# A change to a kernel

A Trainium2 kernel in raw Bass for eight cores. Each change is traced through the code before it is run; then its result is given, and at the end why.

## The inputs

From the reference program:

~~~python
kernel_name = 'mk_prb_d1_jaxref_r8_a3f553'
~~~

The reference program's inputs, by name, type and shape, before any split over the cores:

~~~text
L0_attn_hidden_states: float32 [2, 2048, 128]
L0_attn_Wqkv: float32 [128, 384]
L0_attn_bqkv: float32 [384]
L0_attn_Wout: float32 [128, 128]
L0_attn_bout: float32 [128]
L0_ffn_Wqkv: float32 [6, 128, 3072]
L0_ffn_q_scale: float32 [6, 64]
L0_ffn_k_scale: float32 [6, 64]
L0_ffn_Wo: float32 [6, 1024, 128]
L0_ffn_ln_g: float32 [6, 128]
L0_ffn_ln_b: float32 [6, 128]
L0_ffn_W1: float32 [6, 128, 682]
L0_ffn_b1: float32 [6, 682]
L0_ffn_W2: float32 [6, 341, 128]
L0_ffn_b2: float32 [6, 128]
~~~

## The kernel

This version passes the check below. Parts that the changes do not touch are left out, as marked.

~~~python
import math
from collections import namedtuple
from contextlib import ExitStack
import numpy as np
import concourse.bass as bass
from concourse import mybir
P = 128
BATCH, SEQ, D = 2, 2048, 128
DEPTH, HEADS, DH = 6, 16, 64
INNER = HEADS * DH
WIN = 32
WINS = P // WIN
HALF = DH // 2
# ... lines 14 to 17 left out
NH, NDH, NM = 16, 8, 64
NL = SEQ // NM
PINV_ITERS = 6
PAIRS = NH // 2
EPS = 1e-5
# ... lines 23 to 28 left out
LOCAL = HALO_TILES + SLAB_TILES
# ... lines 30 to 33 left out
LN_TILES = BT + LOCAL
CHUNK = 4 * P
CHUNKS = SEQ // CHUNK
UH = HEADS // 2
UW = UH * DH
UP = UH // 2
R_SCALE = 256.0
# ... lines 41 to 44 left out
C_IDENT = C_ROT + 4 * LOCAL * DH
# ... lines 46 to 64 left out
    half = np.arange(0, DH, 2, dtype=np.float32)
# ... lines 66 to 74 left out
    for k, tab in enumerate([cos * sc * QK_SCALE, sin * sc * QK_SCALE, cos / sc, sin / sc]):
# ... lines 76 to 91 left out
def after(eng, sem, n):
    if n >= 0:
        eng.wait_ge(sem, n + 1)
# ... lines 95 to 104 left out
def program(nc, hid, slab, a_wqkv, a_bqkv, a_wout, a_bout, wqkv, q_scale, k_scale, wo, ln_g, ln_b, w1, b1, w2, b2,
# ... lines 106 to 110 left out
    with ctx:
        def sb(name, shape, dt=fp32, scope=ctx):
            return scope.enter_context(nc.sbuf_tensor(name, shape, dt))
        def sem(name):
            return ctx.enter_context(nc.semaphore(name))
        psum = ctx.enter_context(nc.psum_tensor("psum", [P, 8 * 512], fp32))
        bank = [psum[:, i * 512:(i + 1) * 512] for i in range(8)]
# ... lines 118 to 121 left out
        ident = consts[:, C_IDENT:C_IDENT + P]
# ... lines 123 to 131 left out
        def rows(h):
            return slice(64 * h, 64 * h + 64)
# ... lines 134 to 137 left out
        wo_sb = sb("wo_sb", [P, HEADS // 2, D])
        tab = sb("tab", [P, 2, 4, LOCAL, DH])
        w_in = [sem("w_in0"), sem("w_in1")]
        wo_in, w1_in, w2_in = sem("wo_in"), sem("w1_in"), sem("w2_in")
        w_high, w_low, f_tab = (sem(n) for n in ("w_high", "w_low", "f_tab"))
# ... lines 143 to 149 stand in the diff
            sp.dma_start(w2_sb[:, 0:2, :], w2[layer, 0:2 * P, :].rearrange("(c p) n -> p c n", p=P)).then_inc(w2_in, 16)
            sp.dma_start(w2_sb[0:FROWS[2], 2, :], w2[layer, 2 * P:FF, :]).then_inc(w2_in, 16)
        def make_table(layer, k):
            for hf in range(2):
                dst, src = slice(hf * HALF, (hf + 1) * HALF), (hf + k) % 2
# ... lines 155 to 162 left out
        with ExitStack() as ny:
# ... lines 164 to 177 left out
            zb = sb("zb", [P, PAIRS, 2 * NDH], scope=ny)
# ... lines 179 to 183 left out
            with ExitStack() as scope:
                xtok = sb("xtok", [P, LN_TILES, D], scope=scope)
                stats = sb("stats0", [P, LN_TILES, 6], scope=scope)
                small = sb("small0", [P, 6, LN_TILES], scope=scope)
                xn = sb("xn0", [P, 2, 4, D], scope=scope)
# ... lines 189 to 191 left out
                STATS = 7
                x_first, x_zero, s_newton = sem("x_first"), sem("x_zero"), sem("s_newton")
                with nc.Block() as block:
# ... lines 195 to 242 left out
                    def _(dve):
                        mean, var, diff, r, sq = (small[:, k, :] for k in (0, 1, 2, 4, 5))
                        def moments(n):
                            first, end = BATCHES[n]
                            b, done = slice(first, end), STATS * n + end
# ... lines 248 to 357 left out
                    def _(pe):
# ... lines 359 to 375 left out
                        for n, (first, count) in enumerate(GROUPS):
# ... lines 377 to 383 left out
                            if n == len(GROUPS) - 1:
# ... lines 385 to 387 left out
                                for k in range(2):
                                    nc.tensor.matmul(bank[2 + 2 * k][:, 0:NM], aw[:, k * D:(k + 1) * D], xl[:, :], start=True, stop=True)\
                                        .then_inc(a_lp, 1)
                            step(lambda k: plain_unit(n - 1 - k) if 0 <= n - 1 - k < CHUNKS else None)
                        pe.wait_ge(s_put, len(GROUPS))
# ... lines 393 to 402 stand in the diff
                p3T = sb("p3T", [P, 2, CHUNK], scope=inner)
                nmx, nm2 = sb("nmx", [P, 2], scope=inner), sb("nm2", [P, 2, 2], scope=inner)
                sum3, sum1, rsum3 = (sb("sum3", [P, 2, 2], scope=inner), sb("sum1", [P, 2], scope=inner),
# ... lines 406 to 409 left out
                b_s, b_half, b_max, b_e, b_sum, b_rs, b_z, b_tr, b_u, b_zT, b_ztr, b_pick = (
                    sem(n) for n in ("b_s", "b_half", "b_max", "b_e", "b_sum", "b_rs", "b_z", "b_tr", "b_u", "b_zT", "b_ztr", "b_pick"))
                b_pT_act, b_pT_dve = sem("b_pT_act"), sem("b_pT_dve")
# ... lines 413 to 421 stand in the diff
                        s2 = bank[7][:, 0:PAIRS * NM].rearrange("p (n m) -> p n m", m=NM)
                        nc.vector.tensor_reduce(pick[:, :, :], ident.rearrange("p (g a c) -> p a c g", g=4, a=2), AX.X, ALU.add)\
# ... lines 424 to 426 left out
                        def landmarks_max():
                            dve.wait_ge(c_x, 1)
                            dve.wait_ge(c_s, 1)
                            nc.vector.tensor_reduce(m2[:, :], s2, AX.X, ALU.max).then_inc(c_x, 1)
                            dve.wait_ge(c_x, 2)
                            nc.vector.tensor_tensor(e2[:, :, :], s2, m2[:, :].unsqueeze(2).broadcast_to([P, PAIRS, NM]),
                                                    ALU.subtract).then_inc(c_x, 1)
                        def landmarks_norm():
                            dve.wait_ge(c_x, 4)
                            nc.vector.tensor_reduce(d2[:, :], e2[:, :, :], AX.X, ALU.add).then_inc(c_x, 1)
# ... lines 437 to 447 stand in the diff
                                after(dve, b_max, u.g - 2)
                                for h in range(2):
                                    after(dve, b_s, 2 * u.g + h)
                                    nc.vector.tensor_reduce(nm2[:, u.slot, h:h + 1], s3[h], AX.X, ALU.max, negate=True).then_inc(b_half, 1)
# ... lines 452 to 508 left out
                    def _(pe):
# ... lines 510 to 540 left out
                        def step(at):
# ... lines 542 to 566 left out
                            if u:
# ... lines 568 to 572 left out
                                products(u, 2)
# ... lines 574 to 597 stand in the diff
                            v = viT if it else x2T
                            for g in range(GR):
                                after(pe, i_v, n + g)
                                product(bank[2 * g], v, x2, g).then_inc(i_kv, 1)
                                product(bank[2 * g + 1], x2, v, g).then_inc(i_kvt, 1)
                            for g in range(GR):
                                after(pe, i_kvT, n + g)
                                after(pe, i_t1, n + g)
                                product(bank[2 * g], kvT, ti, g).then_inc(i_a, 1)
                            for g in range(GR):
                                after(pe, i_t2, n + g)
                                product(bank[2 * g], kvT, ti, g).then_inc(i_b, 1)
                            for g in range(GR):
                                after(pe, i_t3, n + g)
# ... lines 612 to 619 stand in the diff
                        for i in range(2, PIECES):
# ... lines 621 to 623 left out
                    def _(pool):
                        nc.gpsimd.memset(yp[:, :, :], 0.0).then_inc(y_zero, 1)
                        for i in range(PIECES):
# ... lines 627 to 630 left out
                            nc.gpsimd.tensor_tensor(wqkv_lo[:, 0, c], stage[:, i % 2, :], wqkv_hi[:, 0, c], ALU.subtract).then_inc(w_low, 1)
# ... lines 632 to 635 left out
                    def _(dve):
                        for it in range(PINV_ITERS):
                            n = GR * it
                            for k, (ready, done) in enumerate(((i_kv, i_t1), (i_a, i_t2), (i_b, i_t3))):
                                for g in range(GR):
# ... lines 641 to 647 stand in the diff
                        nc.vector.tensor_copy(yp[:, :, 0:2 * NDH], bank[0][:, 0:PAIRS * 2 * NDH].rearrange("p (n c) -> p n c", c=2 * NDH))
                    @block.scalar
# ... lines 650 to 656 stand in the diff
                                after(act, i_kvt, n + g)
                                nc.scalar.copy(kvT[:, g, :, :], lane(2 * g + 1)).then_inc(i_kvT, 1)
                            for g in range(GR):
                                after(act, i_vn, n + g)
                                nc.scalar.mul(viT[:, g, :, :], lane(2 * g + 1), 0.25).then_inc(i_v, 1)
        with ExitStack() as scope:
            def buf(name, shape, dt=fp32):
                return sb(name, shape, dt, scope)
            xs_hi, xs_lo = buf("xs_hi", [P, 2, P], part), buf("xs_lo", [P, 2, P], part)
# ... lines 666 to 685 stand in the diff
            hb = buf("hb", [P, FK, P])
            TABLE_AT = {1: (0,), 8: (1,), 9: (2, 3)}
            OWN_START = N_UNITS
            p1 = buf("p1", [P, 2, NH, NM])
            p1T = buf("p1T", [P, PAIRS, P])
            oTa = buf("oTa", [P, P])
# ... lines 692 to 704 stand in the diff
            den_done, rden_ready, p_ready = sem("den_done"), sem("rden_ready"), sem("p_ready")
            pT_mm, pT_ready, av_mm, oT_ready = (sem(n) for n in ("pT_mm", "pT_ready", "av_mm", "oT_ready"))
# ... lines 707 to 714 stand in the diff
            bA, bT, bS, bX, bO, bY, bF = bank[0:2], bank[2], bank[3], bank[4], bank[5], bank[6], bank[7]
            s1 = psum[:, 0:NH * NM].rearrange("p (h m) -> p h m", m=NM)
# ... lines 717 to 724 left out
            with nc.Block() as block:
                @block.sync
                def _(sp):
                    def step(at, own):
# ... lines 729 to 744 left out
                        if u and u.half == 1:
# ... lines 746 to 751 left out
                            for x in range(2):
                                tok, by_win = vtok[:, u.slot, x, :, :, :], v2[x * 64:x * 64 + 2 * WIN, u.slot, :, :, :, :]
                                sp.dma_start(by_win[WIN:2 * WIN, 0, :, :, :], tok[0:WIN, :, :, :]).then_inc(v2_ready[u.slot], 16)
                                for w in range(1, WINS):
                                    sp.dma_start(by_win[:, w, :, :, :], tok[(w - 1) * WIN:(w + 1) * WIN, :, :, :])\
                                        .then_inc(v2_ready[u.slot], 16)
                    pipeline(step)
                @block.gpsimd
                def _(pool):
                    nc.gpsimd.memset(vtok[:, 1, :, :, :, :], 0.0)
                    nc.gpsimd.memset(kb[:, :, :, P:P + WIN], 0.0).then_inc(init, 1)
                    def step(at, own):
                        t = own(1)
                        if t is not None:
                            after(pool, d_rd, t)
                            nc.gpsimd.tensor_tensor(p1[:, t % 2, :, :], p1[:, t % 2, :, :],
# ... lines 768 to 780 stand in the diff
                                s = u.g - 2 * FIRST[layer - 1]
                                c = slice((s - 2) * PIECE, (s - 1) * PIECE)
                                if 2 <= s <= PIECES + 1:
                                    pool.wait_ge(w_high, PIECES * layer + s - 1)
                                    nc.gpsimd.tensor_tensor(wqkv_lo[:, layer % 2, c], stage[:, s % 2, :], wqkv_hi[:, layer % 2, c],
                                                            ALU.subtract).then_inc(w_low, 1)
                                for k in TABLE_AT.get(s, ()):
                                    after(pool, k_used, final_unit(layer - 2))
# ... lines 789 to 800 stand in the diff
                            after(pool, v_mm, 2 * (u.n - 2) + 1)
                            nc.gpsimd.tensor_tensor(xs_lo[:, u.slot, :], xa[:, u.t * P:(u.t + 1) * P], xs_hi[:, u.slot, :],
                                                    ALU.subtract).then_inc(xs_low, 1)
                        u = at(2)
                        if u:
                            after(pool, rden_ready, u.g)
                            nc.gpsimd.tensor_tensor(e[:, u.half, :, :], e[:, u.half, :, :],
                                                    rden[:, u.half, :].unsqueeze(2).broadcast_to([P, UH, 2 * WIN]),
                                                    ALU.mult).then_inc(p_ready, 1)
                    pipeline(step)
                @block.scalar
                def _(act):
                    def step(at, own):
# ... lines 814 to 844 left out
                        if u:
                            after(act, sub_done, u.g)
# ... lines 847 to 859 stand in the diff
                            after(act, f2_val, u.n - 1)
                            nc.scalar.activation(xnT[:, :], bF[:, P:2 * P], ACT.Identity,
                                                 scale=par[:, u.layer, B_G:B_G + 1], bias=par[:, u.layer, B_B:B_B + 1]).then_inc(f2_xT, 1)
                        u = at(3)
# ... lines 864 to 872 stand in the diff
                            after(act, y_mm, u.n - 2)
                            nc.scalar.copy(oT[:, u.slot, u.half, :, :], bO[:, :].rearrange("p (c q) -> p c q", c=4)).then_inc(oT_ready, 1)
# ... lines 875 to 879 left out
                        if t is not None:
                            after(act, d_tr, t)
                            after(act, d_o, t - 1)
                            nc.scalar.copy(p1T[:, :, :], psum[:, 2 * 512:4 * 512].rearrange("p (n c) -> p n c", n=PAIRS)).then_inc(d_pT, 1)
# ... lines 884 to 920 left out
                        if u:
                            for layer in range(1, DEPTH):
                                s = u.g - 2 * FIRST[layer - 1]
                                c = slice((s - 1) * PIECE, s * PIECE)
                                if 1 <= s <= PIECES:
                                    act.wait_ge(w_in[(s - 1) % 2], 16 * (PIECES // 2 * layer + (s - 1) // 2 + 1))
                                    after(act, v_mm, final_unit(layer - 2))
                                    nc.scalar.copy(wqkv_hi[:, layer % 2, c], stage[:, (s - 1) % 2, :]).then_inc(w_high, 1)
                    pipeline(step)
                @block.vector
                def _(dve):
                    s_view = bS[:, :].rearrange("p (h c) -> p h c", c=2 * WIN)
                    def add_to_stream(source, t, done, scalar, op0):
                        for h in range(2):
                            dst = xa[rows(h), t * P + h:(t + 1) * P + h]
# ... lines 936 to 943 stand in the diff
                        if u and u.half == 1:
# ... lines 945 to 947 left out
                            else:
                                for h in range(2):
                                    dst = xa[rows(h), u.t * P + h:(u.t + 1) * P + h]
# ... lines 951 to 969 left out
                        if u:
                            after(dve, max_done, u.g)
                            after(dve, pT_mm, u.g - 2)
                            nc.vector.tensor_tensor(e[:, u.half, :, :], s_view, sm[:, u.half, :].unsqueeze(2).broadcast_to([P, UH, 2 * WIN]),
                                                    ALU.subtract).then_inc(sub_done, 1)
                        t = own(2)
                        if t is not None:
                            after(dve, d_y, t)
                            nc.vector.tensor_tensor(att[:, t, :], bS[:, 0:D], att[:, t, :], ALU.add).then_inc(d_add, 1)
                        t = own(0)
                        if t is not None:
# ... lines 981 to 983 left out
                            after(dve, d_max, t)
# ... lines 985 to 1005 stand in the diff
                        if v and v.half == 1:
                            after(dve, f2_y, v.n)
                            y2 = bY[:, P:2 * P]
                            if v.n < HALO_TILES:
                                add_to_stream(y2, v.t, f2_halo, earlier, ALU.mult)
                                dve.wait_ge(f2_halo, 2)
                                for h in range(2):
                                    dst = xa[rows(h), v.t * P + h:(v.t + 1) * P + h]
                                    last = nc.vector.tensor_scalar(dst, dst, par_halo[rows(h), :], None, ALU.add)
# ... lines 1015 to 1030 stand in the diff
                            after(dve, k_sq, u.g)
# ... lines 1032 to 1045 stand in the diff
                        t = own(0)
                        if t is not None:
                            after(dve, d_e, t)
                            after(dve, d_rd, t - 1)
                            nc.vector.tensor_reduce(d1[:, :], p1[:, t % 2, :, :], AX.X, ALU.add).then_inc(d_sum, 1)
# ... lines 1051 to 1087 stand in the diff
                def _(pe):
                    def project(u, out_bank, first, done):
# ... lines 1090 to 1092 left out
                        nc.tensor.matmul(out_bank, xs_lo[:, u.slot, :], wqkv_hi[:, lb, c], start=False, stop=True).then_inc(done, 1)
                    def up(u, dst, first, done):
# ... lines 1095 to 1099 left out
                        last.then_inc(done, 1)
                    def step(at, own):
                        u = at(2)
                        if u:
                            after(pe, qb_ready, u.g)
                            after(pe, kb_ready, u.g)
                            after(pe, sub_done, u.g - 1)
                            nc.tensor.matmul(bS[:, :], identb[:, :], mask[:, 0 if u.t == HALO_TILES else 1, :], start=True, stop=True)
# ... lines 1108 to 1116 stand in the diff
                            after(pe, v_raw, N_UNITS - 1)
                            after(pe, k_used, N_UNITS - 1)
# ... lines 1119 to 1124 left out
                        if t is not None:
                            after(pe, d_oT, t)
                            nc.tensor.matmul(bS[:, 0:D], oTa[:, :], awout[:, :], start=True, stop=True).then_inc(d_y, 1)
# ... lines 1128 to 1157 left out
                        if u:
# ... lines 1159 to 1162 left out
                            last.then_inc(qT_mm, 1)
                        u = at(8)
                        if u and u.half == 1:
# ... lines 1166 to 1171 left out
                                                        start=(k == 0), stop=(k == FK - 1))
# ... lines 1173 to 1192 stand in the diff
                            after(pe, kb_ready, N_UNITS - 1)
# ... lines 1194 to 1206 left out
                        if u:
                            after(pe, kn_ready, u.g)
                            after(pe, qb_ready, u.g)
                            for c in range(UP):
                                last = nc.tensor.transpose(bT[:, c * P:(c + 1) * P], qkn[:, 1, 2 * c:2 * c + 2, :].rearrange("p a d -> p (a d)"), ident)
# ... lines 1212 to 1218 stand in the diff
                                after(pe, f2_res, u.n - 2)
                            for c in range(4):
                                last = nc.tensor.matmul(bY[:, 0:P], wo_sb[:, u.half * 4 + c, :], oT[:, u.slot, u.half, c, :],
# ... lines 1222 to 1243 left out
            with nc.Block() as block:
# ... lines 1245 to 1252 left out
                def _(dve):
                    for h in range(2):
                        after(dve, fin_mm, h)
                        dst = att[:, :, 64 * h:64 * h + 64]
# ... lines 1257 to 1279 left out
        before = np.zeros((max(-start, 0), D), x.dtype)
# ... lines 1281 to 1294 left out
~~~

## The check

Each version is built for the chip and then run in the instruction-level simulator with its race detector on. The run must end, and the outputs must be finite and agree with the reference within bounds. A version can fail by a data race, a semaphore race, a deadlock, NaN or inf, wrong values, a read of memory that it has not written, or a refusal by the build. The simulator fills memory that was never written with NaN and refuses most reads of bytes that still belong to an earlier tile. The race detector takes semaphore waits and drains, with what follows from them, as order. Queue order serves between TensorE's matmuls and transposes, except in the row-tile case below; on another engine it does not order a compute instruction's write after an earlier compute instruction's read, whatever the distance. It also counts as data races, when nothing orders them, two engines on one PSUM bank and 32-partition quadrant, reads included; two matmuls from different row tiles of one tiling mode into one bank and quadrant; and two Pool instructions in which different Q7 cores both read or both write the same 16 partitions, the cores being counted from each operand's start partition. A wait on an engine's compute instruction covers its earlier compute instructions. Most reads of SBUF or PSUM bytes last written under another tensor's name are refused, padding included.

## Change 1, to the kernel above

~~~diff
--- before.py
+++ after.py
@@ -143,7 +143,9 @@
         def load_wqkv(sp, layer, i):
             sp.dma_start(stage[:, i % 2, :], wqkv[layer, :, i * PIECE:(i + 1) * PIECE]).then_inc(w_in[i % 2], 16)
         def load_wo(sp, layer):
-            sp.dma_start(wo_sb[:, :, :], wo[layer, :, :, :]).then_inc(wo_in, 16)
+            for x in range(2):
+                for h in range(2):
+                    sp.dma_start(wo_sb[rows(x), h:HEADS // 2:2, :], wo[layer, rows(h), x:HEADS // 2:2, :]).then_inc(wo_in, 16)
         def load_w1(sp, layer):
             sp.dma_start(w1_sb[:, layer % 2, :], w1[layer, :, :]).then_inc(w1_in, 16)
         def load_w2(sp, layer):
@@ -393,10 +395,10 @@
                         for k, c in enumerate(Q_PARTS):
                             nc.tensor.matmul(bank[k][:, 0:c.stop - c.start], aw[:, 0:D], xq[:, c], start=True, stop=True).then_inc(a_q, 1)
             GR, PER = 4, PAIRS // 4
-            x2 = sb("x2", [P, GR, PER, P], scope=ny)
+            x2 = sb("x2", [P, GR, PER, NM], scope=ny)
             e2 = sb("e2", [P, PAIRS, NM], scope=ny)
             m2, d2 = sb("m2", [P, PAIRS], scope=ny), sb("d2", [P, PAIRS], scope=ny)
-            idc = sb("idc", [P, 3, P], scope=ny)
+            idc = sb("idc", [P, 3, NM], scope=ny)
             c_s, c_x = sem("c_s"), sem("c_x")
             with ExitStack() as inner:
                 p3 = sb("p3", [P, 2, SEQ], scope=inner)
@@ -413,9 +415,9 @@
                 with nc.Block() as block:
                     @block.gpsimd
                     def _(pool):
-                        nc.gpsimd.memset(x2[:, :, :, :], 0.0)
                         for k, v in enumerate((7.0, 15.0, 13.0)):
-                            last = nc.gpsimd.tensor_scalar(idc[:, k, :], ident, v, None, ALU.mult)
+                            for h in range(2):
+                                last = nc.gpsimd.tensor_scalar(idc[rows(h), k, :], ident[rows(h), rows(h)], v, None, ALU.mult)
                         last.then_inc(c_x, 1)
                     @block.vector
                     def _(dve):
@@ -437,11 +439,8 @@
                             dve.wait_ge(c_x, 5)
                             nc.vector.reciprocal(m2[:, :], d2[:, :]).then_inc(c_x, 1)
                             dve.wait_ge(c_x, 6)
-                            x2f = x2[:, :, :, :].rearrange("p g j c -> p (g j) c")
-                            for h in range(2):
-                                nc.vector.tensor_tensor(x2f[rows(h), :, 64 * h:64 * h + 64], e2[rows(h), :, :],
-                                                        m2[rows(h), :].unsqueeze(2).broadcast_to([64, PAIRS, NM]),
-                                                        ALU.mult).then_inc(c_x, 1)
+                            nc.vector.tensor_tensor(x2[:, :, :, :].rearrange("p g j c -> p (g j) c"), e2[:, :, :],
+                                                    m2[:, :].unsqueeze(2).broadcast_to([P, PAIRS, NM]), ALU.mult).then_inc(c_x, 1)
                         def step(at):
                             u = at(0)
                             if u:
@@ -574,24 +573,27 @@
                                 products(u, 3)
                         run_steps(step, PAIRS, 2, plain_unit)
             with ExitStack() as inner:
-                x2T, viT, kvT, ti = (sb(n, [P, GR, PER, P], scope=inner) for n in ("x2T", "viT", "kvT", "ti"))
+                x2T, viT, kvT, ti = (sb(n, [P, GR, PER, NM], scope=inner) for n in ("x2T", "viT", "kvT", "ti"))
                 c_xT = sem("c_xT")
                 i_v, i_kv, i_kvt, i_kvT, i_t1, i_a, i_t2, i_b, i_t3, i_vn = (
                     sem(n) for n in ("i_v", "i_kv", "i_kvt", "i_kvT", "i_t1", "i_a", "i_t2", "i_b", "i_t3", "i_vn"))
                 y_mm_a, y_zero = sem("y_mm_a"), sem("y_zero")
                 with nc.Block() as block:
                     def lane(b):
-                        return bank[b][:, 0:PER * P].rearrange("p (j c) -> p j c", j=PER)
+                        return bank[b][:, 0:PER * NM].rearrange("p (j c) -> p j c", j=PER)
                     def product(out_bank, left_T, right, g):
                         for j in range(PER):
-                            last = nc.tensor.matmul(out_bank[:, j * P:(j + 1) * P], left_T[:, g, j, :], right[:, g, j, :],
-                                                    start=True, stop=True)
+                            for h in range(2):
+                                last = nc.tensor.matmul(out_bank[rows(h), j * NM:(j + 1) * NM], left_T[rows(h), g, j, :],
+                                                        right[rows(h), g, j, :], start=True, stop=True)
                         return last
                     @block.tensor
                     def _(pe):
                         for g in range(GR):
                             for j in range(PER):
-                                last = nc.tensor.transpose(bank[2 * g][:, j * P:(j + 1) * P], x2[:, g, j, :], ident)
+                                for h in range(2):
+                                    last = nc.tensor.matmul(bank[2 * g][rows(h), j * NM:(j + 1) * NM], x2[rows(h), g, j, :],
+                                                            ident[rows(h), rows(h)], start=True, stop=True)
                             last.then_inc(c_xT, 1)
                         for it in range(PINV_ITERS):
                             n = GR * it
@@ -612,8 +614,9 @@
                                 product(bank[2 * g + 1], ti, v, g).then_inc(i_vn, 1)
                         after(pe, i_v, GR * PINV_ITERS + GR - 1)
                         for m in range(PAIRS):
-                            last = nc.tensor.matmul(bank[0][:, m * 2 * NDH:(m + 1) * 2 * NDH], viT[:, m // PER, m % PER, :],
-                                                    zb[:, m, :], start=True, stop=True)
+                            for h in range(2):
+                                last = nc.tensor.matmul(bank[0][rows(h), m * 2 * NDH:(m + 1) * 2 * NDH],
+                                                        viT[rows(h), m // PER, m % PER, :], zb[rows(h), m, :], start=True, stop=True)
                         last.then_inc(y_mm_a, 1)
                     @block.sync
                     def _(sp):
@@ -641,7 +644,7 @@
                                     after(dve, ready, n + g)
                                     if k == 0:
                                         after(dve, i_vn, n + g - GR)
-                                    nc.vector.tensor_tensor(ti[:, g, :, :], idc[:, k, :].unsqueeze(1).broadcast_to([P, PER, P]),
+                                    nc.vector.tensor_tensor(ti[:, g, :, :], idc[:, k, :].unsqueeze(1).broadcast_to([P, PER, NM]),
                                                             lane(2 * g), ALU.subtract).then_inc(done, 1)
                         dve.wait_ge(y_mm_a, 1)
                         dve.wait_ge(y_zero, 1)
@@ -650,7 +653,7 @@
                     def _(act):
                         for g in range(GR):
                             after(act, c_xT, g)
-                            nc.scalar.copy(x2T[:, g, :, :], bank[2 * g][:, 0:PER * P].rearrange("p (j c) -> p j c", j=PER)).then_inc(i_v, 1)
+                            nc.scalar.copy(x2T[:, g, :, :], lane(2 * g)).then_inc(i_v, 1)
                         for it in range(PINV_ITERS):
                             n = GR * it
                             for g in range(GR):
@@ -666,20 +669,20 @@
             sq = buf("sq", [P, 2 * UW])
             ss0, ss = buf("ss0", [P, 2 * UH]), buf("ss", [P, 2, 2 * UH])
             lns, r0 = buf("lns", [P, 2 * UH]), buf("r0", [P, 2, 2 * UH])
-            r1, r = buf("r1", [P, 2 * UH]), buf("r", [P, 2, 2 * UH])
-            rc, rs = (buf(n, [P, 2, 2, UH, DH]) for n in ("rc", "rs"))
+            r1, r2, r = buf("r1", [P, 2 * UH]), buf("r2", [P, 2 * UH]), buf("r", [P, 2, 2 * UH])
+            rc, rs = (buf(n, [P, 2, 2, UH, 2, HALF]) for n in ("rc", "rs"))
             qkn = buf("qkn", [P, 2, UH, DH])
-            qb = buf("qb", [P, UP, WINS, 2, WIN])
+            qb = buf("qb", [P, UP, P])
             kb = buf("kb", [P, 2, UP, WIN + P])
             vtok = buf("vtok", [P, 2, 2, 2, 4, DH])
             v2 = buf("v2", [P, 2, WINS, 2, 4, DH])
             sm = buf("sm", [P, 2, UH])
             e = buf("e", [P, 2, UH, 2 * WIN])
             den, rden = buf("den", [P, UH]), buf("rden", [P, 2, UH])
-            pT = buf("pT", [P, 2, 4, 4, 2, WIN])
+            pT = buf("pT", [P, 2, 4, P])
             oT = buf("oT", [P, 2, 2, 4, P])
             stats, mv, ve = buf("stats", [P, 2, 6]), buf("mv", [P, 2, 2]), buf("ve", [P, 2, 1])
-            lv, v0, v1, vr = (buf(n, [P, 2, 1]) for n in ("lv", "v0", "v1", "vr"))
+            lv, v0, v1, v2n, vr = (buf(n, [P, 2, 1]) for n in ("lv", "v0", "v1", "v2n", "vr"))
             xn = buf("xn", [P, P])
             xnT = buf("xnT", [P, P])
             ge = buf("ge", [P, FK, P])
@@ -692,13 +695,13 @@
             m1, d1, rd1 = buf("m1", [P, NH]), buf("d1", [P, NH]), buf("rd1", [P, 2, NH])
             d_s, d_max, d_sub, d_e, d_sum, d_rd, d_n, d_tr, d_pT, d_o, d_oT, d_y, d_add = (sem(n) for n in (
                 "d_s", "d_max", "d_sub", "d_e", "d_sum", "d_rd", "d_n", "d_tr", "d_pT", "d_o", "d_oT", "d_y", "d_add"))
-            init, zeros = sem("init"), sem("zeros")
+            init = sem("init")
             xs_high, xs_low = sem("xs_high"), sem("xs_low")
             q_mm, k_mm, v_mm = sem("q_mm"), sem("k_mm"), sem("v_mm")
             q_sq, k_sq, v_raw = sem("q_sq"), sem("k_sq"), sem("v_raw")
             ss_sum, ss_ready, ln_done, r0_ready = (sem(n) for n in ("ss_sum", "ss_ready", "ln_done", "r0_ready"))
-            nt_sq, nt_half, r_ready = sem("nt_sq"), sem("nt_half"), sem("r_ready")
-            q_used, k_used, rot_ready = sem("q_used"), sem("k_used"), sem("rot_ready")
+            nt_sq, nt_half, nt_sum, r_ready = sem("nt_sq"), sem("nt_half"), sem("nt_sum"), sem("r_ready")
+            q_used, k_used, rot_q, rot_k = sem("q_used"), sem("k_used"), sem("rot_q"), sem("rot_k")
             qn_ready, kn_ready, qT_mm, kT_mm = sem("qn_ready"), sem("kn_ready"), sem("qT_mm"), sem("kT_mm")
             qb_ready, halo_ready, kb_ready = sem("qb_ready"), sem("halo_ready"), sem("kb_ready")
             s_mm, max_done, sub_done, e_ready = (sem(n) for n in ("s_mm", "max_done", "sub_done", "e_ready"))
@@ -707,8 +710,8 @@
             y_mm, y_used = sem("y_mm"), sem("y_used")
             v2_ready = [sem("v2_ready0"), sem("v2_ready1")]
             v2_tail = sem("v2_tail")
-            f1_mm, f1_stat, f1_mv, f1_ve, f1_ln, f1_r0, f1_nt, f1_r = (
-                sem(n) for n in ("f1_mm", "f1_stat", "f1_mv", "f1_ve", "f1_ln", "f1_r0", "f1_nt", "f1_r"))
+            f1_mm, f1_stat, f1_mv, f1_ve, f1_ln, f1_r0, f1_nt, f1_ns, f1_r = (
+                sem(n) for n in ("f1_mm", "f1_stat", "f1_mv", "f1_ve", "f1_ln", "f1_r0", "f1_nt", "f1_ns", "f1_r"))
             f2_norm, f2_tr, f2_xT = (sem(n) for n in ("f2_norm", "f2_tr", "f2_xT"))
             f2_gate, f2_val, f2_gelu, f2_h, f2_y, f2_halo, f2_res = (
                 sem(n) for n in ("f2_gate", "f2_val", "f2_gelu", "f2_h", "f2_y", "f2_halo", "f2_res"))
@@ -768,13 +771,42 @@
                                                     rd1[:, t % 2, :].unsqueeze(2).broadcast_to([P, NH, NM]), ALU.mult).then_inc(d_n, 1)
                         u = at(1)
                         if u:
+                            h = u.half
+                            after(pool, r0_ready, u.g)
+                            after(pool, r_ready, u.g - 1)
+                            nc.gpsimd.tensor_tensor(r1[:, :], r0[:, h, :], r0[:, h, :], ALU.mult).then_inc(nt_sq, 1)
+                            after(pool, nt_sq, u.g)
+                            nc.gpsimd.tensor_tensor(r2[:, :], r1[:, :], ss[:, h, :], ALU.mult).then_inc(nt_half, 1)
+                            after(pool, nt_half, u.g)
+                            nc.gpsimd.tensor_scalar(r1[:, :], r2[:, :], -0.5 * R_SCALE ** 2, 1.5, ALU.mult, ALU.add).then_inc(nt_sum, 1)
+                            after(pool, nt_sum, u.g)
+                            after(pool, kn_ready, u.g - 2)
+                            nc.gpsimd.tensor_tensor(r[:, h, :], r1[:, :], r0[:, h, :], ALU.mult).then_inc(r_ready, 1)
+                        u = at(1)
+                        if u:
                             after(pool, r_ready, u.g)
-                            after(pool, rot_ready, u.g)
+                            after(pool, rot_q, u.g)
+                            after(pool, qT_mm, u.g - 1)
+                            nc.gpsimd.tensor_tensor(qkn[:, 0, :, :], rc[:, u.half, 0, :, :, :].rearrange("p h f d -> p h (f d)"),
+                                                    r[:, u.half, 0:UH].unsqueeze(2).broadcast_to([P, UH, DH]), ALU.mult).then_inc(qn_ready, 1)
+                        u = at(1)
+                        if u:
+                            after(pool, r_ready, u.g)
+                            after(pool, rot_k, u.g)
                             after(pool, kT_mm, u.g - 1)
-                            for k, done in enumerate((qn_ready, kn_ready)):
-                                nc.gpsimd.tensor_tensor(qkn[:, k, :, :], rc[:, u.half, k, :, :],
-                                                        r[:, u.half, k * UH:(k + 1) * UH].unsqueeze(2).broadcast_to([P, UH, DH]),
-                                                        ALU.mult).then_inc(done, 1)
+                            nc.gpsimd.tensor_tensor(qkn[:, 1, :, :], rc[:, u.half, 1, :, :, :].rearrange("p h f d -> p h (f d)"),
+                                                    r[:, u.half, UH:2 * UH].unsqueeze(2).broadcast_to([P, UH, DH]), ALU.mult).then_inc(kn_ready, 1)
+                        u = at(6)
+                        if u and u.half == 1:
+                            i = u.slot
+                            after(pool, f1_r0, u.n)
+                            after(pool, f1_r, u.n - 2)
+                            nc.gpsimd.tensor_scalar(v1[:, i, :], v0[:, i, :], v0[:, i, :], ve[:, i, :], ALU.mult, ALU.mult).then_inc(f1_nt, 1)
+                            after(pool, f1_nt, u.n)
+                            nc.gpsimd.tensor_scalar(v2n[:, i, :], v1[:, i, :], -0.5, 1.5, ALU.mult, ALU.add).then_inc(f1_ns, 1)
+                            after(pool, f1_ns, u.n)
+                            after(pool, f2_norm, u.n - 2)
+                            nc.gpsimd.tensor_scalar(vr[:, i, :], v2n[:, i, :], v0[:, i, :], None, ALU.mult).then_inc(f1_r, 1)
                         u = at(0)
                         if u:
                             for layer in range(1, DEPTH):
@@ -789,12 +821,21 @@
                                     make_table(layer, k)
                         u = at(0)
                         if u:
-                            for k, used in enumerate((q_used, k_used)):
-                                after(pool, used, u.g)
-                                for hf in range(2):
-                                    dst = rc[:, u.half, k, :, hf * HALF:(hf + 1) * HALF]
-                                    last = nc.gpsimd.tensor_tensor(dst, dst, rs[:, u.half, k, :, (1 - hf) * HALF:(2 - hf) * HALF], ALU.add)
-                            last.then_inc(rot_ready, 1)
+                            after(pool, q_used, u.g)
+                            whole = rc[:, u.half, 0, :, :, :].rearrange("p h f d -> p (h f d)")
+                            nc.gpsimd.tensor_tensor(whole, whole, rs[:, u.half, 0, :, :, :].rearrange("p h f d -> p (h f d)"), ALU.add)\
+                                .then_inc(rot_q, 1)
+                        u = at(0)
+                        if u:
+                            after(pool, k_used, u.g)
+                            whole = rc[:, u.half, 1, :, :, :].rearrange("p h f d -> p (h f d)")
+                            nc.gpsimd.tensor_tensor(whole, whole, rs[:, u.half, 1, :, :, :].rearrange("p h f d -> p (h f d)"), ALU.add)\
+                                .then_inc(rot_k, 1)
+                        u = at(0)
+                        if u:
+                            after(pool, ss_sum, u.g)
+                            after(pool, nt_half, u.g - 2)
+                            nc.gpsimd.tensor_scalar(ss[:, u.half, :], ss0[:, :], 1e-24, None, ALU.max).then_inc(ss_ready, 1)
                         u = at(-1)
                         if u and u.half == 0:
                             after(pool, xs_high, u.n)
@@ -847,13 +888,9 @@
                             nc.scalar.activation(e[:, u.half, :, :], e[:, u.half, :, :], ACT.Exp).then_inc(e_ready, 1)
                         u = at(1)
                         if u:
-                            act.wait_ge(zeros, 1)
                             after(act, qT_mm, u.g)
                             after(act, s_mm, u.g - 1)
-                            for hp in range(2):
-                                last = nc.scalar.copy(qb[rows(hp), :, :, hp, :],
-                                                      bT[rows(hp), :].rearrange("p (c w q) -> p c w q", c=UP, w=WINS))
-                            last.then_inc(qb_ready, 1)
+                            nc.scalar.copy(qb[:, :, :], bT[:, :].rearrange("p (c q) -> p c q", c=UP)).then_inc(qb_ready, 1)
                         u = at(7)
                         if u and u.half == 1:
                             after(act, f2_tr, u.n)
@@ -864,9 +901,7 @@
                         if u:
                             after(act, pT_mm, u.g)
                             after(act, av_mm, u.g - 2)
-                            for x in range(2):
-                                last = nc.scalar.copy(pT[rows(x), u.half, :, :, x, :], bX[rows(x), :].rearrange("p (i j q) -> p i j q", i=4, j=4))
-                            last.then_inc(pT_ready, 1)
+                            nc.scalar.copy(pT[:, u.half, :, :], bX[:, :].rearrange("p (i j) -> p i j", i=4)).then_inc(pT_ready, 1)
                         u = at(4)
                         if u:
                             after(act, av_mm, u.g)
@@ -936,8 +971,6 @@
                             last = nc.vector.scalar_tensor_tensor(out=dst, in0=source[rows(h), :], scalar=scalar[rows(h), :], in1=dst,
                                                                   op0=op0, op1=ALU.add)
                         last.then_inc(done, 1)
-                    nc.vector.memset(qb[:, :, :, :, :], 0.0)
-                    nc.vector.memset(pT[:, :, :, :, :, :], 0.0).then_inc(zeros, 1)
                     nc.vector.tensor_tensor(par_halo[:, :], par[:, 0, B_B2:B_B2 + 1], earlier, ALU.mult).then_inc(f2_halo, 1)
                     def step(at, own):
                         u = at(6)
@@ -985,21 +1018,22 @@
                             after(dve, d_tr, t - 2)
                             nc.vector.tensor_tensor(p1[:, t % 2, :, :], s1, m1[:, :].unsqueeze(2).broadcast_to([P, NH, NM]), ALU.subtract)\
                                 .then_inc(d_sub, 1)
-                        u, f = at(0), at(6)
-                        f = f if f and f.half == 1 else None
                         def rotate(u, k, source, ready, done):
-                            by_head = source.rearrange("p (h d) -> p h d", d=DH)
+                            by_head = source.rearrange("p (h f d) -> p h f d", f=2, d=HALF)
                             dve.wait_ge(f_tab, 4 * (u.layer + 1))
                             after(dve, ready, u.g)
                             after(dve, kn_ready, u.g - 2)
-                            for out, i in ((rc, 2 * k), (rs, 2 * k + 1)):
-                                last = nc.vector.tensor_tensor(out[:, u.half, k, :, :], by_head,
-                                                               tab[:, u.layer % 2, i, u.t:u.t + 1, :].broadcast_to([P, UH, DH]), ALU.mult)
+                            for out, i in ((rc[:, u.half, k, :, :, :], 2 * k), (rs[:, u.half, k, :, ::-1, :], 2 * k + 1)):
+                                last = nc.vector.tensor_tensor(out, by_head,
+                                                               tab[:, u.layer % 2, i, u.t:u.t + 1, :].rearrange("p t (f d) -> p t f d", f=2)
+                                                               .broadcast_to([P, UH, 2, HALF]), ALU.mult)
                             last.then_inc(done, 1)
-                        if f:
-                            after(dve, f1_mm, f.n)
-                            after(dve, f1_mv, f.n - 2)
-                            nc.vector.bn_stats(stats[:, f.slot, :], bF[:, 0:P]).then_inc(f1_stat, 1)
+                        u = at(6)
+                        if u and u.half == 1:
+                            after(dve, f1_mm, u.n)
+                            after(dve, f1_mv, u.n - 2)
+                            nc.vector.bn_stats(stats[:, u.slot, :], bF[:, 0:P]).then_inc(f1_stat, 1)
+                        u = at(0)
                         if u:
                             rotate(u, 0, bA[0][:, :], q_sq, q_used)
                         v = at(8)
@@ -1015,16 +1049,19 @@
                                 last.then_inc(f2_res, 1)
                             else:
                                 add_to_stream(y2, v.t, f2_res, par[:, v.layer, B_B2:B_B2 + 1], ALU.add)
-                        if f:
-                            after(dve, f1_stat, f.n)
-                            after(dve, f2_norm, f.n - 2)
-                            nc.vector.bn_aggr(mv[:, f.slot, :], stats[:, f.slot, :]).then_inc(f1_mv, 1)
+                        u = at(6)
+                        if u and u.half == 1:
+                            after(dve, f1_stat, u.n)
+                            after(dve, f2_norm, u.n - 2)
+                            nc.vector.bn_aggr(mv[:, u.slot, :], stats[:, u.slot, :]).then_inc(f1_mv, 1)
+                        u = at(0)
                         if u:
                             rotate(u, 1, bA[1][:, :], k_sq, k_used)
-                        if f:
-                            after(dve, f1_mv, f.n)
-                            after(dve, f1_nt, 2 * (f.n - 2) + 1)
-                            nc.vector.tensor_scalar(ve[:, f.slot, :], mv[:, f.slot, 1:2], EPS, None, ALU.add).then_inc(f1_ve, 1)
+                        u = at(6)
+                        if u and u.half == 1:
+                            after(dve, f1_mv, u.n)
+                            after(dve, f1_nt, u.n - 2)
+                            nc.vector.tensor_scalar(ve[:, u.slot, :], mv[:, u.slot, 1:2], EPS, None, ALU.add).then_inc(f1_ve, 1)
                         u = at(0)
                         if u:
                             after(dve, q_sq, u.g)
@@ -1032,14 +1069,13 @@
                             after(dve, ss_ready, u.g - 1)
                             nc.vector.tensor_reduce(ss0[:, :], sq[:, :].rearrange("p (h d) -> p h d", d=DH), AX.X, ALU.add)\
                                 .then_inc(ss_sum, 1)
-                            after(dve, ss_sum, u.g)
-                            after(dve, nt_half, u.g - 2)
-                            nc.vector.tensor_scalar(ss[:, u.half, :], ss0[:, :], 1e-24, None, ALU.max).then_inc(ss_ready, 1)
                         u = at(2)
                         if u:
                             after(dve, e_ready, u.g)
                             after(dve, rden_ready, u.g - 1)
                             nc.vector.tensor_reduce(den[:, :], e[:, u.half, :, :], AX.X, ALU.add).then_inc(den_done, 1)
+                        u = at(2)
+                        if u:
                             after(dve, den_done, u.g)
                             after(dve, p_ready, u.g - 2)
                             nc.vector.reciprocal(rden[:, u.half, :], den[:, :]).then_inc(rden_ready, 1)
@@ -1051,37 +1087,11 @@
                             after(dve, d_sum, t)
                             after(dve, d_n, t - 2)
                             nc.vector.reciprocal(rd1[:, t % 2, :], d1[:, :]).then_inc(d_rd, 1)
-                        u, f = at(0), at(6)
-                        f = f if f and f.half == 1 else None
-                        if u:
-                            h = u.half
-                            after(dve, r0_ready, u.g)
-                            after(dve, r_ready, u.g - 1)
-                            nc.vector.tensor_tensor(r1[:, :], r0[:, h, :], r0[:, h, :], ALU.mult).then_inc(nt_sq, 1)
-                        if f:
-                            i = f.slot
-                            after(dve, f1_r0, f.n)
-                            nc.vector.tensor_tensor(v1[:, i, :], v0[:, i, :], v0[:, i, :], ALU.mult).then_inc(f1_nt, 1)
-                        if u:
-                            after(dve, nt_sq, u.g)
-                            nc.vector.scalar_tensor_tensor(out=r1[:, :], in0=r1[:, :], scalar=-0.5 * R_SCALE ** 2,
-                                                           in1=ss[:, h, :], op0=ALU.mult, op1=ALU.mult).then_inc(nt_half, 1)
-                        if f:
-                            after(dve, f1_nt, 2 * f.n)
-                            nc.vector.scalar_tensor_tensor(out=v1[:, i, :], in0=v1[:, i, :], scalar=-0.5, in1=ve[:, i, :], op0=ALU.mult,
-                                                           op1=ALU.mult).then_inc(f1_nt, 1)
-                        if u:
-                            after(dve, nt_half, u.g)
-                            after(dve, kn_ready, u.g - 2)
-                            nc.vector.scalar_tensor_tensor(out=r[:, h, :], in0=r1[:, :], scalar=1.5, in1=r0[:, h, :],
-                                                           op0=ALU.add, op1=ALU.mult).then_inc(r_ready, 1)
-                        if f:
-                            after(dve, f1_nt, 2 * f.n + 1)
-                            nc.vector.scalar_tensor_tensor(out=vr[:, i, :], in0=v1[:, i, :], scalar=1.5, in1=v0[:, i, :], op0=ALU.add,
-                                                           op1=ALU.mult).then_inc(f1_r, 1)
-                            after(dve, f1_r, f.n)
-                            after(dve, f2_tr, f.n - 1)
-                            nc.vector.tensor_scalar(xn[:, :], bF[:, 0:P], mv[:, i, 0:1], vr[:, i, :], ALU.subtract, ALU.mult)\
+                        u = at(6)
+                        if u and u.half == 1:
+                            after(dve, f1_r, u.n)
+                            after(dve, f2_tr, u.n - 1)
+                            nc.vector.tensor_scalar(xn[:, :], bF[:, 0:P], mv[:, u.slot, 0:1], vr[:, u.slot, :], ALU.subtract, ALU.mult)\
                                 .then_inc(f2_norm, 1)
                     pipeline(step)
                 @block.tensor
@@ -1108,9 +1118,11 @@
                             for c in range(UP):
                                 for w in range(WINS):
                                     i = ((c // 2 * 2 + w // 2) * 2 + c % 2) * 2 * WIN
-                                    last = nc.tensor.matmul(
-                                        bS[rows(w % 2), i:i + 2 * WIN], qb[:, c, w, :, :].rearrange("p a q -> p (a q)"),
-                                        kb[:, u.half, c, w * WIN:w * WIN + 2 * WIN], start=False, stop=True, skip_group_check=True)
+                                    for a in range(2):
+                                        at_row = (w % 2 * 2 + a) * WIN
+                                        last = nc.tensor.matmul(
+                                            bS[at_row:at_row + WIN, i:i + 2 * WIN], qb[rows(a), c, w * WIN:(w + 1) * WIN],
+                                            kb[rows(a), u.half, c, w * WIN:w * WIN + 2 * WIN], start=False, stop=True, skip_group_check=True)
                             last.then_inc(s_mm, 1)
                         t = own(0)
                         if t is not None:
@@ -1173,20 +1185,21 @@
                             last.then_inc(f2_y, 1)
                         u = at(4)
                         if u:
-                            pe.wait_ge(zeros, 1)
                             after(pe, pT_ready, u.g)
                             pe.wait_ge(v2_ready[u.slot], V2_TILE * (u.n // 2 + 1))
                             pe.wait_ge(v2_tail, V2_TAIL * (u.n + 1))
                             after(pe, oT_ready, u.g - 1)
                             if at(8) and at(8).half == 1:
                                 after(pe, f2_h, at(8).n)
-                            by_pair = bO[:, :].rearrange("p (a x w q) -> p a x w q", a=2, x=2, w=WINS)
+                            by_head = bO[:, :].rearrange("p (a h w q) -> p a h w q", a=2, h=2, w=WINS)
                             for a in range(2):
                                 for w in range(WINS):
                                     for h in range(2):
-                                        last = nc.tensor.matmul(
-                                            by_pair[rows(h), a, :, w, :], v2[:, u.slot, w, u.half, a * 2 + h, :],
-                                            pT[:, u.half, a * 2 + w // 2, w % 2 * 2 + h, :, :], start=True, stop=True)
+                                        j = (w % 2 * 2 + h) * WIN
+                                        for x in range(2):
+                                            last = nc.tensor.matmul(
+                                                by_head[rows(x), a, h, w, :], v2[rows(x), u.slot, w, u.half, a * 2 + h, :],
+                                                pT[rows(x), u.half, a * 2 + w // 2, j:j + WIN], start=True, stop=True)
                             last.then_inc(av_mm, 1)
                         t = own(1)
                         if t is not None:
@@ -1212,7 +1225,7 @@
                             last.then_inc(kT_mm, 1)
                         u = at(5)
                         if u:
-                            pe.wait_ge(wo_in, 16 * (u.layer + 1))
+                            pe.wait_ge(wo_in, 64 * (u.layer + 1))
                             after(pe, oT_ready, u.g)
                             if u.half == 0:
                                 after(pe, y_used, u.n - 1)
~~~

### Trace

1. The diff in order.
 - `load_wo`: one DMA becomes four, into permuted places of `wo_sb`, on `wo_in`.
 - `x2`, `idc`: last dim 128 becomes 64.
 - Pool landmark block: `memset(x2)` goes; `idc` is written per 64-row half.
 - `landmarks_norm`: two writes of `x2` become one; `c_x` gets one increment fewer.
 - Pseudo-inverse: `x2T, viT, kvT, ti` halve; `product`, the transpose and the `bank[0]` product split by `h`.
 - Main buffers: `r2`, `v2n` are added; `qb`, `pT` shrink; `rc`, `rs` get an axis.
 - Semaphores: `zeros`, `rot_ready` go; `nt_sum`, `rot_q`, `rot_k`, `f1_ns` come.
 - Pool gains the Newton steps, the f1 steps, the q/k split and the `ss` clamp.
 - ACT: `qb` and `pT` become plain copies. DVE: memsets, Newton and clamp go; `rotate` writes `rs` reversed.
 - PE: scores, AV and the `wo_in` count change.

2. Does the `wo` permutation match AV? Formerly AV wrote `by_pair[rows(h), a, x, w, :]`: head (a,h,x) at rows h, chunk 2a+x. Now `by_head[rows(x), a, h, w, :]` puts it at rows x, chunk 2a+h. The load puts `wo[layer, rows(h), x:8:2]` in `wo_sb[rows(x), h:8:2]`. For a=1, h=0, x=1, half 0: output at rows 64-127, chunk 2; its weight comes from rows 0-63, chunk 3, the old place. All four (x,h) pairs cover `wo_sb`. Four DMAs give 64 per layer, and the wait is `64 * (u.layer + 1)`: 64 at layer 0, 384 at layer 5. By the Trainium skill's DMA page only a full count means landed data; the wait asks for all four. The caller's guard on reloading is not printed and is not altered.

3. Is `c_x` still consistent? Pool gives 1, DVE max 2, subtract 3, ACT's step 4 (not printed), sum 5, reciprocal 6, `x2` 7. Every printed wait is at most 6. `x2` is now written whole by one instruction of [128, 16, 64], so the removed zeros are not read.

4. Could the halved Pool writes of `idc` put two Q7 cores on the same partitions? Cores count from the operand's start: rows(0) puts cores 0-3 on 0-63, rows(1) puts cores 0-3 on 64-127. All six instructions keep that mapping. The full-width memset, which would have put cores 4-7 on 64-127, is removed from this block; the next full-width Pool write (`memset(yp)`) lies in another `nc.Block()`. `last.then_inc(c_x, 1)` covers the earlier five.

5. Pseudo-inverse. In `product`, h=0 reads partitions 0-63 and writes rows 0-63; h=1 reads 64-127 and writes 64-127. Are two row tiles in one bank and quadrant? Row tile 0 takes quadrants 0,1, row tile 64 takes 2,3: no shared quadrant. The x2 transpose by `ident[rows(h), rows(h)]` and the final product have the same split. Columns run 0 to 255 (PER=4 by 64), which is `lane`'s range. For block-diagonal operands the diagonal blocks are all that was nonzero. `idc` holds multiples of a 64-identity in each half, which `ti` subtracts from correctly.

6. Scores. `at_row = (w % 2 * 2 + a) * WIN`: w=0 gives 0 and 32; w=3 gives 64 and 96. Tile a=0 owns quadrants 0,2 and a=1 owns 1,3, so no two 64-row tiles meet. The mask matmul runs with K=128, another tiling mode, and covers both row tiles. Its `start=True` sets the bits over the whole bank; the scores use `start=False` and accumulate once per element. Positions 0/32/64/96 are the ones the Trainium skill's TensorE page lists. The row `w%2*64 + a*32 + q` equals the old (a q) packing.

7. AV. `rows(x)` is row tile and output half alike, so quadrants stay apart. `j = (w % 2 * 2 + h) * WIN` runs 0, 32, 64, 96 and selects the old j of `pT`. The plain ACT copies fill `qb` (4x128) and `pT` (4x128) wholly. Their guards `s_mm, u.g-1` and `av_mm, u.g-2` remain. With every byte written, `zeros` has no further purpose.

8. `rotate`: source half f times table half f goes to `rs` half 1-f. The old Pool add took `rs` half 1-hf into `rc` half hf; the new add of whole rows gives the same sum. The output has three free dims, one at step -32. The reuse wait `kn_ready, u.g-2` covers q's multiply too, which precedes it on Pool. `rot_q`/`rot_k` wait on `q_used`/`k_used`. q's write waits for `qT_mm, u.g-1`, k's for `kT_mm, u.g-1`: each matches its reader.

9. Newton on Pool. `r1 = r0*r0`, `r2 = r1*ss`, `r1 = -0.5*R²*r2 + 1.5`, `r = r1*r0`: the old formula. Is `r1` overwritten while read? The third step waits `nt_half, u.g`; the next unit's first waits `r_ready, u.g-1`, which also covers the old `r2` read. `ss[half]` is rewritten after `nt_half, u.g-2`, itself after `r0_ready`. `ss0` is reduced again only after `ss_ready, u.g-1`. `r[h]` waits `kn_ready, u.g-2`. All operands are SBUF, so the PSUM ban on Pool is kept.

10. f1 on Pool. `v1 = v0*v0*ve`, `v2n = 1.5 - 0.5*v1`, `vr = v2n*v0`. `f1_nt` now counts once per tile, and `ve` waits `f1_nt, u.n-2`: tile 2 waits for 1, tile 0 for nothing. `v1` and `v2n` reuse are closed by `f1_r, u.n-2`, `vr` by `f2_norm, u.n-2`. DVE waits `f1_r, u.n` before `xn`.

11. Can the new Pool order deadlock? Newton is at(1), so its `r0_ready` rests on the clamp that Pool issued a tick earlier. q/k at(1) precede f1. f1 at(6) waits `f1_r0`, which needs DVE's `ve`; DVE before that needs `kn_ready` of at(2), from a previous tick, and `q_sq`/`k_sq`. Then Pool does rot and the clamp at(0). A cycle would need ACT to wait for this tick's `ss_ready` ahead of `f1_r0`; ACT's order there is left out, so it stays an open risk. On DVE, `ve` precedes the reduction that gives `ss_sum`, and `xn` comes last, after everything Pool needs from that tick.

12. Weighing: no printed line fails. Removed names have no printed remaining use. Buffers mostly shrink; the additions are tiny. The riskiest new access is the score accumulation from two row tiles into `bS`, closed by `at_row` giving each tile its own quadrants. The remaining doubts are the unprinted ACT order against Pool's f1-before-clamp order, and the builder's view of the `::-1` slice. The forecast is a pass.

Verdict before the run: it passes the check (chance of passing: 69 in 100).

### Result

The version passed the check.

## Why change 1 passed

A near version deadlocked:

~~~text
DeadlockException: Deadlock detected!
simulate(): machine quiescent with 6 timeline(s) still parked — deadlock:
  Core 0: PL waits for ACT, ACT waits for DVE, DVE waits for PL.
  Core 0: PL is stuck at I-3167 (EventSemaphore, just before kernel.py:804): f1_r0 (Sem227) is 4 and must be >= 5. ACT I-5397 (Activation, kernel.py:931) would add 1, but comes 3 instructions after I-5393, where ACT is stuck; 26 more instructions would add to it.
  Core 0: ACT is stuck at I-5393 (EventSemaphore, just before kernel.py:928): f1_ve (Sem225) is 4 and must be >= 5. DVE I-8055 (TensorScalarPtr, kernel.py:1064) would add 1, but DVE is stuck at it; 26 more instructions would add to it.
[cut]
~~~

From that version to this one:

~~~diff
--- before.py
+++ after.py
@@ -1061,5 +1061,5 @@
                         if u and u.half == 1:
                             after(dve, f1_mv, u.n)
-                            after(dve, f1_nt, 2 * (u.n - 2))
+                            after(dve, f1_nt, u.n - 2)
                             nc.vector.tensor_scalar(ve[:, u.slot, :], mv[:, u.slot, 1:2], EPS, None, ALU.add).then_inc(f1_ve, 1)
                         u = at(0)
~~~

Pool now runs the f1 chain, and `v1` is one `tensor_scalar` that increments `f1_nt` once per tile. Before, DVE incremented it twice, and `ve` waited on `after(dve, f1_nt, 2 * (f.n - 2) + 1)`. The easiest slip is to keep the doubled index. The version keeps it right with `after(dve, f1_nt, u.n - 2)`: since `after` waits for n + 1, tile n needs n - 1 increments, those of tiles 0 to n - 2. These also cover the last read of the same `ve` slot.

The near version differs only in that line: `after(dve, f1_nt, 2 * (u.n - 2))` needs 2n - 3. Tile 3 needs 3, which tiles 0 to 2 give. Tile 4 needs 5, while the earlier tiles give 4. The fifth increment is tile 4's own `v1`, which waits on `f1_r0`; ACT first waits on `f1_ve`, which that `ve` would increment.

The message prints this cycle: Pool has `f1_r0` at 4 and needs 5, ACT has `f1_ve` at 4 and needs 5, and DVE is stuck at I-8055. The cut text names no value for DVE's wait, but the message says "DVE waits for PL"; of the two waits before that `ve`, DVE itself raises `f1_mv`, and only `f1_nt` is raised by Pool. The deciding rule comes from the code: a wait must not need an increment that depends on the instruction it holds back.

The trace in hindsight. The forecast was right. Step 10 decided it: "`f1_nt` now counts once per tile, and `ve` waits `f1_nt, u.n-2`", with tile 2 waiting for 1. Continued, tile 4 waits for 3 of the 4 increments already issued. Steps 3 and 5 give wrong sizes: `PAIRS` is 8, so `PER` is `PAIRS // 4`, which is 2 and not 4. The `x2` write is therefore [128, 8, 64], not [128, 16, 64], and `lane` covers columns 0 to 127, not 0 to 255. Neither slip changes the outcome, since one instruction still writes all of `x2` and the products still fill exactly the range of `lane`. Step 12 ranked the scores in `bS` as the riskiest access, while the near version broke at the count that step 10 closed. Step 11 rested on ACT's order, whose lines are left out; the run shows no deadlock from Pool's f1 steps standing ahead of the clamp. The doubt about the `::-1` slice is settled for the build and the simulator. A run on a chip is not run.

To carry over. When a chain moves to another engine and two instructions become one, recount the increments per tile and rescale every wait on that semaphore. Try the first several tiles, since here the doubled index still held at tile 3 and locked at tile 4.
